# A change to a kernel

A Trainium2 kernel in Tile. Each change is traced through the code before it is run; then its result is given, and at the end why.

## The reference

~~~python
import numpy as np
import jax
import jax.numpy as jnp
def _softmax(x, axis=-1):
    return jax.nn.softmax(x, axis=axis)
def _gelu(x):
    return jax.nn.gelu(x, approximate=True)
def _silu(x):
    return jax.nn.silu(x)
def _sigmoid(x):
    return jax.nn.sigmoid(x)
def _layernorm(x, axis=-1, eps=1e-05):
    m = jnp.mean(x, axis=axis, keepdims=True)
    v = jnp.var(x, axis=axis, keepdims=True)
    return (x - m) / jnp.sqrt(v + eps)
def _scatter_add(tgt, idx, src, axis=0):
    return tgt.at[idx].add(src)
def _segment_sum(src, seg, n):
    return jax.ops.segment_sum(src, seg, n)
kernel_name = 'mk_prb_d1_jaxref_r4_f2f730'
def setup_inputs(seed: int=0):
    np.random.seed(seed)
    _w = jnp.asarray
    def _L0_attn_setup():
        import jax, jax.numpy as jnp
        import numpy as np
        D_MODEL = 256
        N_HEADS = 16
        HEAD_DIM = D_MODEL // N_HEADS
        ROPE_BASE = 10000.0
        def _rope(q, k):
            S, Dh = (q.shape[1], q.shape[-1])
            inv_freq = 1.0 / ROPE_BASE ** (jnp.arange(0, Dh, 2, dtype=jnp.float32) / Dh)
            t = jnp.arange(S, dtype=jnp.float32)
            freqs = jnp.outer(t, inv_freq)
            emb = jnp.concatenate([freqs, freqs], axis=-1)
            cos = jnp.cos(emb)[None, :, None, :]
            sin = jnp.sin(emb)[None, :, None, :]
            def rotate_half(v):
                v1, v2 = (v[..., :Dh // 2], v[..., Dh // 2:])
                return jnp.concatenate([-v2, v1], axis=-1)
            return (q * cos + rotate_half(q) * sin, k * cos + rotate_half(k) * sin)
        key = jax.random.key(seed)
        ks = jax.random.split(key, 5)
        B, S = (1, 1024)
        scale = 1.0 / np.sqrt(D_MODEL)
        x = jax.random.normal(ks[0], (B, S, D_MODEL), dtype=jnp.float32)
        Wq = jax.random.normal(ks[1], (D_MODEL, D_MODEL), dtype=jnp.float32) * scale
        Wk = jax.random.normal(ks[2], (D_MODEL, D_MODEL), dtype=jnp.float32) * scale
        Wv = jax.random.normal(ks[3], (D_MODEL, D_MODEL), dtype=jnp.float32) * scale
        Wo = jax.random.normal(ks[4], (D_MODEL, D_MODEL), dtype=jnp.float32) * scale
        return {'x': x, 'Wq': Wq, 'Wk': Wk, 'Wv': Wv, 'Wo': Wo}
    _L0_attn_in = _L0_attn_setup()
    def _L0_ffn_setup():
        import jax, jax.numpy as jnp
        import numpy as np
        TOPK = 4
        key = jax.random.key(seed)
        ks = jax.random.split(key, 9)
        B, T, D = (4, 512, 256)
        E, H = (32, 128)
        HS = H * TOPK
        s = lambda k, shape, fan: jax.random.normal(k, shape, dtype=jnp.float32) / np.sqrt(fan)
        return {'x': jax.random.normal(ks[0], (B, T, D), dtype=jnp.float32), 'router_w': s(ks[1], (E, D), D), 'router_bias': jnp.zeros((E,), dtype=jnp.float32), 'gate_w': s(ks[2], (E, H, D), D), 'up_w': s(ks[3], (E, H, D), D), 'down_w': s(ks[4], (E, D, H), H), 'sgate_w': s(ks[5], (HS, D), D), 'sup_w': s(ks[6], (HS, D), D), 'sdown_w': s(ks[7], (D, HS), HS)}
    _L0_ffn_in = _L0_ffn_setup()
    _d = {'L0_attn_x': _L0_attn_in['x'], 'L0_attn_Wq': _L0_attn_in['Wq'], 'L0_attn_Wk': _L0_attn_in['Wk'], 'L0_attn_Wv': _L0_attn_in['Wv'], 'L0_attn_Wo': _L0_attn_in['Wo'], 'L0_ffn_router_w': _L0_ffn_in['router_w'], 'L0_ffn_router_bias': _L0_ffn_in['router_bias'], 'L0_ffn_gate_w': _L0_ffn_in['gate_w'], 'L0_ffn_up_w': _L0_ffn_in['up_w'], 'L0_ffn_down_w': _L0_ffn_in['down_w'], 'L0_ffn_sgate_w': _L0_ffn_in['sgate_w'], 'L0_ffn_sup_w': _L0_ffn_in['sup_w'], 'L0_ffn_sdown_w': _L0_ffn_in['sdown_w']}
    _x0 = _d['L0_attn_x']
    _d['L0_attn_x'] = jax.random.normal(jax.random.fold_in(jax.random.key(seed), 1), (16, 512, 256), dtype=_x0.dtype)
    del _x0
    return _d
def reference(L0_attn_x, L0_attn_Wq, L0_attn_Wk, L0_attn_Wv, L0_attn_Wo, L0_ffn_router_w, L0_ffn_router_bias, L0_ffn_gate_w, L0_ffn_up_w, L0_ffn_down_w, L0_ffn_sgate_w, L0_ffn_sup_w, L0_ffn_sdown_w):
    def _L0_attn_ref(x, Wq, Wk, Wv, Wo):
        import jax, jax.numpy as jnp
        import numpy as np
        D_MODEL = 256
        N_HEADS = 16
        HEAD_DIM = D_MODEL // N_HEADS
        ROPE_BASE = 10000.0
        def _rope(q, k):
            S, Dh = (q.shape[1], q.shape[-1])
            inv_freq = 1.0 / ROPE_BASE ** (jnp.arange(0, Dh, 2, dtype=jnp.float32) / Dh)
            t = jnp.arange(S, dtype=jnp.float32)
            freqs = jnp.outer(t, inv_freq)
            emb = jnp.concatenate([freqs, freqs], axis=-1)
            cos = jnp.cos(emb)[None, :, None, :]
            sin = jnp.sin(emb)[None, :, None, :]
            def rotate_half(v):
                v1, v2 = (v[..., :Dh // 2], v[..., Dh // 2:])
                return jnp.concatenate([-v2, v1], axis=-1)
            return (q * cos + rotate_half(q) * sin, k * cos + rotate_half(k) * sin)
        B, S, _ = x.shape
        H, Dh = (N_HEADS, HEAD_DIM)
        q = (x @ Wq.T).reshape(B, S, H, Dh)
        k = (x @ Wk.T).reshape(B, S, H, Dh)
        v = (x @ Wv.T).reshape(B, S, H, Dh)
        q, k = _rope(q, k)
        scale = 1.0 / np.sqrt(Dh)
        scores = jnp.einsum('bqhd,bkhd->bhqk', q, k) * scale
        causal = jnp.triu(jnp.ones((S, S), dtype=bool), k=1)
        scores = jnp.where(causal, -jnp.inf, scores)
        attn = jax.nn.softmax(scores, axis=-1)
        out = jnp.einsum('bhqk,bkhd->bqhd', attn, v).reshape(B, S, H * Dh)
        return out @ Wo.T
    def _L0_ffn_ref(x, router_w, router_bias, gate_w, up_w, down_w, sgate_w, sup_w, sdown_w):
        import jax, jax.numpy as jnp
        import numpy as np
        TOPK = 4
        B, T, D = x.shape
        flat = x.reshape(B * T, D)
        logits = flat.astype(jnp.float32) @ router_w.T + router_bias
        scores = jax.nn.softmax(logits, axis=-1)
        topk_scores, topk_idx = jax.lax.top_k(scores, TOPK)
        topk_scores = topk_scores / jnp.clip(topk_scores.sum(axis=-1, keepdims=True), 1e-12, None)
        h = jax.nn.silu(jnp.einsum('nd,ehd->neh', flat, gate_w)) * jnp.einsum('nd,ehd->neh', flat, up_w)
        expert_out = jnp.einsum('neh,edh->ned', h, down_w)
        sel = jnp.take_along_axis(expert_out, topk_idx[:, :, None], axis=1)
        out = (sel * topk_scores.astype(flat.dtype)[:, :, None]).sum(axis=1)
        out = out + jax.nn.silu(flat @ sgate_w.T) * (flat @ sup_w.T) @ sdown_w.T
        return out.reshape(B, T, D)
    x = L0_attn_x
    xn = _layernorm(x, axis=-1)
    x = x + _L0_attn_ref(xn, L0_attn_Wq, L0_attn_Wk, L0_attn_Wv, L0_attn_Wo) + _L0_ffn_ref(xn, L0_ffn_router_w, L0_ffn_router_bias, L0_ffn_gate_w, L0_ffn_up_w, L0_ffn_down_w, L0_ffn_sgate_w, L0_ffn_sup_w, L0_ffn_sdown_w)
    return x
_drawn_inputs = setup_inputs
def setup_inputs(seed=0):
    import zlib
    import numpy as np
    out = dict(_drawn_inputs(seed))
    spreads = {'L0_ffn_router_bias': (0.0, 0.1)}
    factors = {}
    for name, (base, spread) in spreads.items():
        noise = np.random.default_rng([zlib.crc32(name.encode()), seed]).standard_normal(out[name].shape)
        drawn = base * np.exp(spread * noise) if base else spread * noise
        out[name] = jnp.asarray(drawn.astype(out[name].dtype))
    for name, factor in factors.items():
        out[name] = (out[name] * factor).astype(out[name].dtype)
    return out
~~~

## The kernel

This version passes the check below. Parts that the changes do not touch are left out, as marked.

~~~python
from contextlib import ExitStack
import numpy as np
import concourse.bass as bass
import concourse.tile as tile
from concourse import mybir
from concourse._compat import with_exitstack
from concourse.ap import dram_disjoint_views
from concourse.masks import make_identity
F32 = mybir.dt.float32
BF16 = mybir.dt.bfloat16
F16 = mybir.dt.float16
I32 = mybir.dt.int32
U32 = mybir.dt.uint32
AF = mybir.ActivationFunctionType
ALU = mybir.AluOpType
AX = mybir.AxisListType
PSUM = bass.MemoryType.PSUM
DRAM = bass.MemoryType.DRAM
P = 128
B, S, D = 16, 512, 256
NT = S // P
T = B * NT
NH, DH, HP = 16, 16, 32
NC = NH * HP // P
E, H, TOPK = 32, 128, 4
HS = H * TOPK
HB = 128
BLK, BC = 2 * HB, 2
NBLK = -(-((B * S * TOPK + E * (HB - 1)) // HB) // 2)
NJ = -(-NBLK // P)
XROWS = NBLK * BLK + E * HB
NVIEWS = 8
EPS = 1e-5
MASKED = -1e30
LOWEST = -3e38
ROPE_BASE = 10000.0
LAG = 12
ROUNDS = B * 2 * 10
BLOCKS_Q = [[(0, 2, 0), (0, 0, 384)], [(0, 3, 0)], [(1, 2, 0), (1, 0, 384)], [(0, 1, 0), (1, 1, 256)], [(1, 3, 0)]]
BLOCKS_K = [[(0, 0, 0)], [(0, 1, 0), (0, 3, 384)], [(0, 2, 0), (1, 2, 256)], [(1, 0, 0)], [(1, 1, 0), (1, 3, 384)]]
PLACE_K = {(c, k): (j, col) for j, blocks in enumerate(BLOCKS_K) for c, k, col in blocks}
R_ROUTED = 2 * B + 1
R_SCATTER = R_ROUTED + 3
R_MOE = 130
R_LAST = 302
N_FIRST, N_LATE = 10, 4
N_OVER = 4
EARLY = 1 + (R_MOE - LAG - 30) // 20
W_AT, E_AT, ID_AT, ROW = D, D + TOPK, D + 2 * TOPK, D + 2 * TOPK + 1
@with_exitstack
def block_kernel(ctx: ExitStack, tc, x, wqkv, wo, rope, rw, rb, wexp, sg, su, sd, out):
    nc = tc.nc
    ctx.enter_context(tc.manual_schedule())
    const = ctx.enter_context(tc.tile_pool(name="const", bufs=1))
    dram = ctx.enter_context(tc.tile_pool(name="dram", bufs=1, space=DRAM))
    xs = dram.tile([XROWS, ROW], F32, tag="xs", name="xs")
    moe = [dram.tile([B * S + P, D], F32, tag=f"moe{c}", name=f"moe{c}") for c in range(BC)]
    xt_d = dram.tile([B, P, 2, S], F32, tag="xt_d", name="xt_d")
    xn_d = dram.tile([B, P, NT, ROW], F32, tag="xn_d", name="xn_d")
    att_d = dram.tile([B, 2, P, 2, D], F32, tag="att_d", name="att_d")
    ps_q = ctx.enter_context(tc.tile_pool(name="ps_q", bufs=1, space=PSUM))
    ps_k = ctx.enter_context(tc.tile_pool(name="ps_k", bufs=1, space=PSUM))
    psum = ctx.enter_context(tc.tile_pool(name="psum", bufs=4, space=PSUM))
# ... lines 64 to 66 left out
    ident = const.tile([P, P], F32, tag="ident", name="ident")
    make_identity(nc, ident)
    causal = const.tile([P, S], BF16, tag="causal", name="causal")
# ... lines 70 to 74 left out
    junk = const.tile([P, S], BF16, tag="junk", name="junk")
    tri = const.tile([P, P], BF16, tag="tri", name="tri")
    ones = const.tile([P, P], BF16, tag="ones", name="ones")
# ... lines 78 to 82 left out
    rw_sb = const.tile([P, 2, E], F32, tag="rw", name="rw_sb")
    rb_sb = const.tile([P, E], F32, tag="rb", name="rb_sb")
    sg_sb = const.tile([P, 2, HS], F32, tag="sg", name="sg_sb")
    su_sb = const.tile([P, 2, HS], F32, tag="su", name="su_sb")
    sd_sb = const.tile([P, HS // P, D], F32, tag="sd", name="sd_sb")
    wqkv_sb = const.tile([P, 2, 3 * D], F32, tag="wqkv", name="wqkv_sb")
    wo_sb = const.tile([P, 2, D], F32, tag="wo", name="wo_sb")
    rope_sb = const.tile([P, NT, 2, DH // 2], F32, tag="rope", name="rope_sb")
    def load_weights():
        nc.sync.dma_start(wqkv_sb, wqkv.rearrange("(c p) e -> p c e", p=P))
        nc.sync.dma_start(rope_sb, rope)
        nc.sync.dma_start(rw_sb, rw)
        load(1)
        nc.sync.dma_start(sg_sb, sg.rearrange("(c p) h -> p c h", p=P))
        nc.sync.dma_start(su_sb, su.rearrange("(c p) h -> p c h", p=P))
        nc.sync.dma_start(rb_sb, rb.partition_broadcast(P))
        nc.sync.dma_start(sd_sb, sd.rearrange("(c p) d -> p c d", p=P))
        load(2)
        nc.sync.dma_start(wo_sb, wo.rearrange("(c p) e -> p c e", p=P))
    pos = const.tile([P, T, TOPK], I32, tag="pos", name="pos")
    gaps = const.tile([P, E], I32, tag="gaps", name="gaps")
    where = const.tile([P, NJ, BC], I32, tag="where", name="where")
    def bank(shape, name):
        return psum.tile(shape, F32, tag="m", name=name)
    fixed = ctx.enter_context(tc.tile_pool(name="afix", bufs=1))
    qk = [fixed.tile([P, 2 * NH, HP], F32, tag=f"qk{i}", name=f"qk{i}") for i in range(2)]
    va = [
        [fixed.tile([P, NH, HP], F32, tag=f"va{s}{i}", name=f"va{s}{i}") for i in range(NT)]
        for s in range(2)
    ]
    top = [
        [fixed.tile([P, P], F32, tag=f"top{p}{i}", name=f"top{p}{i}") for i in range(NT)]
        for p in range(2)
    ]
    axts = {}
    def fetch(b):
        axts[b] = fixed.tile([P, 2, S], F32, tag="axt", name=f"axt_{b}", bufs=1)
        nc.sync.dma_start(axts[b], xt_d[b])
    def constant_heads(i):
        nc.vector.memset(qk[i], 0.0)
        chunks = qk[i][:, NH:, :].rearrange("p (k h) e -> p k h e", h=4)
        for c in range(2):
            nc.vector.memset(chunks[:, c::2, :, DH + c : DH + c + 1], -1.0)
    def constant_values(s):
        for i in range(NT):
            nc.gpsimd.memset(va[s][i], 0.0)
            nc.gpsimd.memset(va[s][i][:, :, DH : DH + 1], 1.0)
    def constant_maxima():
        for p in range(2):
            for i in range(NT):
                nc.gpsimd.memset(top[p][i], 0.0)
    work = ctx.enter_context(tc.tile_pool(name="awork", bufs=2))
    stages = {}
    def open_pool(name):
        stages[name] = ctx.enter_context(ExitStack())
        return stages[name].enter_context(tc.tile_pool(name=name, bufs=2, side="right"))
    stores = []
    def half(v, b, i2):
        return v[b][:, 2 * i2 : 2 * i2 + 2, :]
    def issue_stores():
        for dst, tile in stores:
            nc.sync.dma_start(dst, tile)
        stores.clear()
    def load_sum(pool, user, b, i2, att=True):
        parts = []
        att = att and b >= EARLY
        for k in range(BC + att):
            tag = f"{user}{k}"
            parts.append(
                pool.tile(
                    [P, 2, D], F32, tag=tag, name=f"{tag}_{b}_{i2}",
                    bufs=(2 if k else 3) + (user == "sum"),
                )
            )
            nc.sync.dma_start(parts[k], half(moe_v[k], b, i2) if k < BC else att_d[b, i2])
        return parts
    spool = open_pool("shared")
    def shared_steps(b, i2, late, sums, xt=None):
        name = f"{b}_{i2}"
        hold = {"xt": xt}
        def load():
            if xt is not None:
                return
            hold["xt"] = spool.tile([P, 2, 2 * P], F32, tag="sxt", name=f"sxt_{name}", bufs=2)
            nc.sync.dma_start(hold["xt"], xt_d[b][:, :, 2 * i2 * P : 2 * (i2 + 1) * P])
        def gate_up(m):
            if m == 2 and late:
                hold["parts"] = load_sum(sums(), "late", b, i2)
            elif m == 2:
                hold["xr"] = spool.tile([P, 2, D], F32, tag="sxr", name=f"sxr_{name}", bufs=2)
                nc.sync.dma_start(hold["xr"], half(x_v, b, i2))
            if m == 0:
                hold["h"] = spool.tile([P, HS // P, 2 * P], F32, tag="hs", name=f"hs_{name}", bufs=2)
            ps = bank([P, 2, 2 * P], f"psgu_{name}_{m}")
            for u, w in ((0, sg_sb), (1, su_sb)):
                for c in range(2):
                    nc.tensor.matmul(
                        ps[:, u, :], lhsT=w[:, c, m * P : (m + 1) * P], rhs=hold["xt"][:, c, :],
                        start=(c == 0), stop=(c == 1),
                    )
            glu(hold["h"][:, m, :], ps, f"s{name}_{m}")
        def down():
            hold["py"] = bank([P, 2, D], f"psd_{name}")
            down_half(0)
        def down_half(il):
            for m in range(HS // P):
                nc.tensor.matmul(
                    hold["py"][:, il, :], lhsT=hold["h"][:, m, il * P : (il + 1) * P],
                    rhs=sd_sb[:, m, :], start=(m == 0), stop=(m == HS // P - 1),
                )
            if il == 0 and late:
                hold["xr"], *parts = hold["parts"]
                for part in parts:
                    nc.vector.tensor_tensor(hold["xr"], hold["xr"], part, ALU.add)
            if il == 1:
                nc.vector.tensor_tensor(hold["xr"], hold["xr"], hold["py"], ALU.add)
                stores.append((half(out_v if late else moe_v[0], b, i2), hold["xr"]))
        return (
            load,
            [lambda m=m: gate_up(m) for m in range(HS // P)],
            [down, lambda: down_half(1)],
        )
    def glu(dst, ps, name):
        th = spool.tile([P, 2 * P], F32, tag="th", name=f"th_{name}", bufs=2)
        nc.scalar.activation(th, ps[:, 0, :], AF.Tanh, scale=0.5)
        gs = spool.tile([P, 2 * P], F32, tag="gs", name=f"gs_{name}", bufs=2)
        nc.vector.scalar_tensor_tensor(gs, th, 1.0, ps[:, 0, :], ALU.add, ALU.mult)
        nc.vector.scalar_tensor_tensor(dst, gs, 0.5, ps[:, 1, :], ALU.mult, ALU.mult)
    def interleaved_shared(halves, late=False, sums=None, xt=None):
        made = [
            shared_steps(b, i2, late, sums, None if n else xt)
            for n, (b, i2) in enumerate(halves)
        ]
        out = []
        for n in range(len(made) + 1):
            dn = made[n - 1][2] if n else []
            gu = made[n][1] if n < len(made) else []
            if gu:
                def begin(n=n):
                    if n == 0 and not late:
                        made[0][0]()
                    made[n][1][0]()
                def go_on(n=n):
                    if n + 1 < len(made):
                        made[n + 1][0]()
                    made[n][1][2]()
                out.append((1.7, begin))
                out.append((1.7, gu[1]))
            if dn:
                out.append((1.7, dn[0]))
            if gu:
                out.append((1.7, go_on))
            if dn:
                out.append((1.7, dn[1]))
            if gu:
                out.append((1.7, gu[3]))
        return (out, made[0][0]) if late else out
    late_halves = [(b, 1) for b in range(B // 2 - N_LATE, B // 2)]
    early_halves = [(b, i2) for b in range(B) for i2 in range(2) if (b, i2) not in late_halves]
    epool = open_pool("early")
    lpool = open_pool("norm")
    ids = epool.tile([P, T + 1], I32, tag="ids", name="ids", bufs=1)
    nc.gpsimd.iota(ids, pattern=[[P, T + 1]], base=0, channel_multiplier=1)
    iota_e = epool.tile([P, E], F32, tag="iota_e", name="iota_e", bufs=1)
    nc.gpsimd.iota(
        iota_e, pattern=[[1, E]], base=0, channel_multiplier=0,
        allow_small_or_imprecise_dtypes=True,
    )
    power = epool.tile([P, NT], F32, tag="power", name="power", bufs=1)
    nc.gpsimd.memset(power, -0.5)
    minus_one = epool.tile([P, NT], F32, tag="minus_one", name="minus_one", bufs=1)
    nc.gpsimd.memset(minus_one, -1.0)
    cum = [epool.tile([P, E], BF16, tag=f"cum{k}", name=f"cum{k}", bufs=1) for k in range(2)]
    nc.gpsimd.memset(cum[0], 0.0)
    chosen_e = epool.tile([P, T, TOPK], F32, tag="chosen_e", name="chosen_e", bufs=1)
    ranks = epool.tile([P, T, E], F32, tag="ranks", name="ranks", bufs=1)
    norms, xns, xts, logits, chosen, before, wts = {}, {}, {}, {}, {}, {}, {}
    def one_hot(pool, b):
        hot = pool.tile([P, NT, TOPK, E], BF16, tag="hot", name=f"hot_{b}", bufs=1)
        nc.vector.tensor_tensor(
            hot,
            chosen_e[:, b * NT : (b + 1) * NT, :].unsqueeze(3).to_broadcast([P, NT, TOPK, E]),
            iota_e.unsqueeze(1).unsqueeze(1).to_broadcast([P, NT, TOPK, E]),
            ALU.is_equal,
        )
        return hot
    def load(b):
        xns[b] = lpool.tile([P, NT, ROW], F32, tag="xn", name=f"xn_{b}", bufs=5)
        n = NT if b else 1
        for i in range(0, NT, n):
            nc.sync.dma_start(xns[b][:, i : i + n, :D], x_v[b][:, i : i + n, :])
    def norm(b):
        bn = lpool.tile([P, NT, 6], F32, tag="bn", name=f"bn_{b}")
        mv = lpool.tile([P, NT, 2], F32, tag="mv", name=f"mv_{b}")
        rs = lpool.tile([P, NT], F32, tag="rs", name=f"rs_{b}")
        for i in range(NT):
            nc.vector.bn_stats(bn[:, i, :], xns[b][:, i, :D])
            nc.vector.bn_aggr(mv[:, i, :], bn[:, i, :])
            if not b:
                nc.vector.tensor_scalar_add(rs[:, i : i + 1], mv[:, i, 1:2], EPS)
                nc.gpsimd.tensor_tensor(rs[:, i : i + 1], rs[:, i : i + 1], power[:, :1], ALU.pow)
        if b:
            nc.gpsimd.tensor_scalar_add(rs, mv[:, :, 1], EPS)
            nc.gpsimd.tensor_tensor(rs, rs, power, ALU.pow)
            nm = lpool.tile([P, NT], F32, tag="nm", name=f"nm_{b}")
            nc.gpsimd.tensor_tensor(nm, mv[:, :, 0], rs, ALU.mult)
            nc.gpsimd.tensor_scalar_mul(nm, nm, -1.0)
            norms[b] = rs, nm
        else:
            norms[b] = rs, mv
    def apply(b, i):
        rs, nm = norms[b]
        here = xns[b][:, i, :D]
        if b:
            nc.scalar.activation(
                here, here, AF.Identity, bias=nm[:, i : i + 1], scale=rs[:, i : i + 1]
            )
        else:
            nc.vector.tensor_scalar(
                here, here, nm[:, i, 0:1], rs[:, i : i + 1], ALU.subtract, ALU.mult
            )
        if i == NT - 1:
            nc.gpsimd.tensor_copy(
                xns[b][:, :, ID_AT].bitcast(I32), ids[:, b * NT : (b + 1) * NT]
            )
    def turn(b, c):
        if c == 0:
            xts[b] = lpool.tile([P, 2, S], F32, tag="xt", name=f"xt_{b}")
        pt = bank([P, S], f"ptx_{b}_{c}")
        for i in range(NT):
            nc.tensor.transpose(
                pt[:, i * P : (i + 1) * P], xns[b][:, i, c * P : (c + 1) * P], ident
            )
        nc.scalar.copy(xts[b][:, c, :], pt)
        nc.scalar.dma_start(xt_d[b][:, c, :], xts[b][:, c, :])
    def route(b):
        pl = bank([P, P], f"pl_{b}")
        for c in range(2):
            for i in range(NT):
                nc.tensor.matmul(
                    pl[i * E : (i + 1) * E, :], lhsT=rw_sb[:, c, :],
                    rhs=xts[b][:, c, i * P : (i + 1) * P],
                    start=(c == 0), stop=(c == 1), skip_group_check=True,
                )
        lt = lpool.tile([P, P], F32, tag="lt", name=f"lt_{b}", bufs=2)
        nc.scalar.copy(lt, pl)
        logits[b] = lt
    def choose(b):
# ... lines 331 to 333 left out
        lg = lpool.tile([P, NT, E], F32, tag="lg", name=f"lg_{b}")
        nc.vector.tensor_tensor(
            lg, pl, rb_sb.unsqueeze(1).to_broadcast([P, NT, E]), ALU.add
        )
        idx8 = lpool.tile([P, NT, 8], U32, tag="idx8", name=f"idx8_{b}")
        top8 = lpool.tile([P, NT, 8], F32, tag="top8", name=f"top8_{b}")
# ... lines 340 to 345 left out
        wt = wts[b] = lpool.tile([P, NT, TOPK], F32, tag="wt", name=f"wt_{b}")
# ... lines 347 to 350 left out
        two = lpool.tile([P, NT, 2, E], BF16, tag="two", name=f"two_{b}")
        nc.gpsimd.tensor_tensor(two, hot[:, :, 0:2, :], hot[:, :, 2:4, :], ALU.add)
        ch = chosen[b] = lpool.tile([P, NT, E], BF16, tag="chosen", name=f"chosen_{b}")
        nc.gpsimd.tensor_tensor(ch, two[:, :, 0, :], two[:, :, 1, :], ALU.add)
        bf = before[b] = lpool.tile([P, NT, E], BF16, tag="before", name=f"before_{b}")
        nc.gpsimd.tensor_copy(bf[:, 0, :], cum[b % 2])
        for i in range(NT):
            nc.gpsimd.tensor_tensor(
                bf[:, i + 1, :] if i + 1 < NT else cum[(b + 1) % 2],
                bf[:, i, :], ch[:, i, :], ALU.add,
            )
    def rank(b):
# ... lines 363 to 368 left out
        half_sums = lpool.tile([P, NT, 2], F32, tag="half_sums", name=f"half_sums_{b}")
        nc.gpsimd.tensor_tensor(half_sums, wt[:, :, 0:2], wt[:, :, 2:4], ALU.add)
        ssum = lpool.tile([P, NT], F32, tag="ssum", name=f"ssum_{b}")
        nc.gpsimd.tensor_tensor(ssum, half_sums[:, :, 0], half_sums[:, :, 1], ALU.add)
        nc.gpsimd.tensor_scalar_max(ssum, ssum, 1e-12)
        nc.gpsimd.tensor_tensor(ssum, ssum, minus_one, ALU.pow)
# ... lines 375 to 379 left out
    empty = epool.tile([P, ROW], F32, tag="empty", name="empty", bufs=1)
    nc.vector.memset(empty, 0.0)
    nc.gpsimd.tensor_copy(empty[:, ID_AT : ID_AT + 1].bitcast(I32), ids[:, T : T + 1])
    none = epool.tile([P, D], F32, tag="none", name="none", bufs=1)
# ... lines 384 to 387 left out
    def made(shape, name, dtype=F32):
        return epool.tile(shape, dtype, tag=name, name=name, bufs=1)
    total, nblk, tokens_end = made([P, E], "total"), made([P, E], "nblk"), made([P, E], "tokens_end")
    ends = [made([P, E], f"ends{k}") for k in range(2)]
    def count():
        pc = bank([P, E], "pc")
        nc.tensor.matmul(pc, lhsT=ones, rhs=cum[B % 2], start=True, stop=True)
        nc.vector.tensor_copy(total, pc)
    def half_blocks():
        up = made([P, E], "up")
        nc.vector.tensor_scalar_add(up, total, float(HB - 1))
        whole = made([P, E], "whole", I32)
        nc.vector.tensor_copy(whole, up)
        nc.vector.tensor_single_scalar(whole, whole, HB.bit_length() - 1, ALU.arith_shift_right)
        nc.vector.tensor_copy(nblk, whole)
    def first_rows():
        nc.vector.tensor_copy(ends[0], nblk)
        step = 1
        while step < E:
            nc.vector.tensor_copy(ends[1][:, :step], ends[0][:, :step])
            nc.vector.tensor_tensor(
                ends[1][:, step:], ends[0][:, step:], ends[0][:, : E - step], ALU.add
            )
            ends.reverse()
            step *= 2
        first = made([P, E], "first")
        nc.vector.tensor_tensor(first, ends[0], nblk, ALU.subtract)
        nc.vector.tensor_scalar_mul(first, first, float(HB))
        nc.vector.tensor_tensor(tokens_end, first, total, ALU.add)
        pools["first"] = first
    def place(b):
        pool = pools["rows"]
        ts = slice(b * NT, (b + 1) * NT)
        at = pool.tile([P, NT, E], F32, tag="at", name=f"at_{b}", bufs=1)
        nc.vector.tensor_tensor(
            at, ranks[:, ts, :], pools["first"].unsqueeze(1).to_broadcast([P, NT, E]), ALU.add
        )
        picks[b] = one_hot(pool, b), at
    picks = {}
    def placed(b):
        hot, at = picks.pop(b)
        pool = pools["rows"]
        picked = pool.tile([P, NT, TOPK, E], F32, tag="picked", name=f"picked_{b}", bufs=1)
        nc.vector.tensor_tensor(
            picked, hot, at.unsqueeze(2).to_broadcast([P, NT, TOPK, E]), ALU.mult
        )
        ts = slice(b * NT, (b + 1) * NT)
        posf = pool.tile([P, NT, TOPK], F32, tag="posf", name=f"posf_{b}", bufs=2)
        nc.vector.tensor_reduce(posf, picked, AX.X, ALU.add)
        nc.vector.tensor_copy(pos[:, ts, :], posf)
    def reload(b):
        rows[b] = pools["rows"].tile([P, NT, ROW], F32, tag="rows", name=f"rows_{b}", bufs=3)
        nc.sync.dma_start(rows[b], xn_d[b])
        waiting.extend(
            (i * TOPK + j, pos[:, b * NT + i, j : j + 1], rows[b][:, i, :])
            for i in range(NT) for j in range(TOPK)
        )
    def scatter(most):
        for _ in range(min(most, len(waiting))):
            n, index, row = waiting.pop(0)
            nc.gpsimd.indirect_dma_start(
                out=views[n % NVIEWS],
                out_offset=bass.IndirectOffsetOnAxis(ap=index, axis=0),
                in_=row,
                in_offset=None,
            )
    def scatter_empty():
        waiting.extend((e, gaps[:, e : e + 1], empty) for e in range(E))
    def block_tables():
        iota_h, iota_r, iota_n = made([P, NJ * BC], "iota_h"), made([P, E], "iota_r"), made([P, 1], "iota_n")
        for dst, pattern, base, k in (
            (iota_h, [[BC * P, NJ], [1, BC]], 0, BC),
            (iota_r, [[HB, E]], NBLK * BLK, 1),
            (iota_n, [[0, 1]], -HB, 1),
        ):
            nc.gpsimd.iota(
                dst.rearrange("p (j c) -> p j c", c=BC) if dst is iota_h else dst,
                pattern=pattern, base=base, channel_multiplier=k,
                allow_small_or_imprecise_dtypes=True,
            )
        def empty_rows():
            at, is_empty = made([P, E], "at"), made([P, E], "is_empty")
            nc.vector.tensor_scalar(at, ends[0], float(HB), iota_n, ALU.mult, ALU.add)
            nc.vector.tensor_tensor(is_empty, at, tokens_end, ALU.is_ge)
            nc.vector.tensor_tensor(at, at, iota_r, ALU.subtract)
            nc.vector.tensor_tensor(at, at, is_empty, ALU.mult)
            nc.vector.tensor_tensor(at, at, iota_r, ALU.add)
            nc.vector.tensor_copy(gaps, at)
        def experts():
            past = made([P, NJ * BC, E], "past")
            nc.vector.tensor_tensor(
                past,
                ends[0].unsqueeze(1).to_broadcast([P, NJ * BC, E]),
                iota_h.unsqueeze(2).to_broadcast([P, NJ * BC, E]),
                ALU.is_le,
            )
            exp_h = made([P, NJ * BC], "exp_h")
            nc.vector.tensor_reduce(exp_h, past, AX.X, ALU.add)
            nc.vector.tensor_scalar_min(exp_h, exp_h, float(E - 1))
            nc.vector.tensor_copy(where.rearrange("p j c -> p (j c)"), exp_h)
        return [empty_rows, experts]
    def on_sync(ap, most):
        _, values = nc.values_load_multi_w_load_instructions(
            ap, engines=[mybir.EngineType.SP], min_val=0, max_val=most,
            skip_runtime_bounds_check_because="a count cut to the last expert's number",
        )
        return values
    def clear_rows(n):
        nc.sync.dma_start(xs[n * HB : (n + 1) * HB, :], empty)
    def clear(n):
        m = moe[1] if n < T // 4 else moe[n - T // 4]
        n = min(n, T // 4)
        r = 4 if n < T // 4 else 1
        nc.sync.dma_start(
            m[n * 4 * P : (n * 4 + r) * P, :].rearrange("(p r) d -> p r d", p=P),
            none.unsqueeze(1).to_broadcast([P, r, D]),
        )
    def expert_steps(pool):
        w, xb, xt, ht, wrow, ybs, who = {}, {}, {}, {}, {}, {}, {}
        def fetch_rows(n):
            xb[n] = pool.tile([P, BC, ROW], F32, tag="xb", name=f"xb_{n}", bufs=5)
            nc.sync.dma_start(
                xb[n], xs[n * BLK : (n + 1) * BLK, :].rearrange("(c p) d -> p c d", p=P)
            )
        def fetch(n):
            w[n] = pool.tile([P, BC, 3 * D + 1], F32, tag="w", name=f"w_{n}", bufs=4)
            for c, e in enumerate(on_sync(where[n % P : n % P + 1, n // P, :], E - 1)):
                nc.sync.dma_start(w[n][:, c, :], wexp[bass.ds(e * P, P), :])
        def turned(n):
            pt = bank([P, 2, BLK], f"pxt_{n}")
            rows = xb[n]
            for c in range(BC):
                for dc in range(2):
                    nc.tensor.transpose(
                        pt[:, dc, c * P : (c + 1) * P], rows[:, c, dc * P : (dc + 1) * P], ident
                    )
            xt[n] = pool.tile([P, 2, BLK], F32, tag="xbt", name=f"xbt_{n}", bufs=2)
            nc.scalar.copy(xt[n], pt)
        def gate_up(n):
            pg = bank([P, 2, BLK], f"pg_{n}")
            rows = xt.pop(n)
            for u in range(2):
                for c in range(BC):
                    for dc in range(2):
                        at = (2 * u + dc) * H
                        nc.tensor.matmul(
                            pg[:, u, c * HB : (c + 1) * HB], lhsT=w[n][:, c, at : at + H],
                            rhs=rows[:, dc, c * HB : (c + 1) * HB],
                            start=(dc == 0), stop=(dc == 1),
                        )
            ht[n] = pool.tile([P, BLK], F32, tag="ht", name=f"ht_{n}", bufs=2)
            glu(ht[n], pg, f"e{n}")
            four = pool.tile([P, BC, TOPK], F32, tag="four", name=f"four_{n}", bufs=2)
            for c in range(BC):
                nc.vector.scalar_tensor_tensor(
                    four[:, c, :], xb[n][:, c, E_AT : E_AT + TOPK], w[n][:, c, 3 * D :],
                    xb[n][:, c, W_AT : W_AT + TOPK], ALU.is_equal, ALU.mult,
                )
            wrow[n] = pool.tile([P, BC], F32, tag="wrow", name=f"wrow_{n}", bufs=3)
            nc.vector.tensor_reduce(wrow[n], four, AX.X, ALU.add)
            who[n] = pool.tile([P, BC], I32, tag="who", name=f"who_{n}", bufs=6)
            nc.vector.tensor_copy(who[n], xb.pop(n)[:, :, ID_AT].bitcast(I32))
        def down(n):
            py = bank([P, BC, D], f"py_{n}")
            h = ht.pop(n)
            for c in range(BC):
                nc.tensor.matmul(
                    py[:, c, :], lhsT=h[:, c * P : (c + 1) * P], rhs=w[n][:, c, 2 * D : 3 * D],
                    start=True, stop=True,
                )
            w.pop(n)
            yb = pool.tile([P, BC, D], F32, tag="yb", name=f"yb_{n}", bufs=4)
            weight = wrow.pop(n)
            for c in range(BC):
                nc.scalar.mul(yb[:, c, :], py[:, c, :], weight[:, c : c + 1])
            ybs[n] = yb
        def add_up(n):
            yb, at = ybs.pop(n), who.pop(n)
            for c in range(BC):
                nc.gpsimd.indirect_dma_start(
                    out=moe[c],
                    out_offset=bass.IndirectOffsetOnAxis(ap=at[:, c : c + 1], axis=0),
                    in_=yb[:, c, :], in_offset=None, compute_op=ALU.add,
                )
        def first(n):
            if n == -2:
                for k in range(4):
                    fetch_rows(k)
                for k in range(2):
                    fetch(k)
            if 0 <= n + 4 < NBLK and n >= 0:
                fetch_rows(n + 4)
            if 0 <= n + 2 < NBLK and n >= 0:
                fetch(n + 2)
            if 0 <= n - 3 < NBLK:
                add_up(n - 3)
            if 0 <= n < NBLK:
                gate_up(n)
        out = []
        for n in range(-2, NBLK + 3):
            out.append((1.75 if 0 <= n < NBLK else 0.0, lambda n=n: first(n)))
            if 0 <= n + 2 < NBLK:
                out.append((0.45, lambda n=n: turned(n + 2)))
            if 0 <= n - 1 < NBLK:
                out.append((0.9, lambda n=n: down(n - 1)))
        return out
    def combine_steps(pool, halves):
        held = {}
        def load(b, i2):
            held[b, i2] = load_sum(pool, "sum", b, i2)
        def add(b, i2):
            xr, *parts = held.pop((b, i2))
            for part in parts:
                nc.vector.tensor_tensor(xr, xr, part, ALU.add)
            stores.append((half(out_v, b, i2), xr))
        def step(n):
            if n < len(halves):
                load(*halves[n])
            if n > 1:
                add(*halves[n - 2])
        return [lambda n=n: step(n) for n in range(len(halves) + 2)]
    kts, qts, ots, oTs, pes, xrs = {}, {}, {}, {}, {}, {}
    def project(b, i):
        if i == 0:
            kts[b] = work.tile([P, NC, S], F32, tag="kt", name=f"kt_{b}")
            qts[b] = work.tile([P, NC, S], F32, tag="qt", name=f"qt_{b}")
        tok = slice(i * P, (i + 1) * P)
        pqk = bank([P, 2 * D], f"pqk_{b}_{i}")
        for c in range(2):
            nc.tensor.matmul(
                pqk, lhsT=axts[b][:, c, tok], rhs=wqkv_sb[:, c, : 2 * D],
                start=(c == 0), stop=(c == 1),
            )
        half = DH // 2
        pq3 = pqk.rearrange("p (a e) -> p a e", e=half)
        tcos = work.tile([P, 4 * NH, half], F32, tag="tcos", name=f"tcos_{b}_{i}", bufs=1)
        tsin = work.tile([P, 4 * NH, half], F32, tag="tsin", name=f"tsin_{b}_{i}", bufs=1)
        for dst, s in ((tcos, 0), (tsin, 1)):
            nc.vector.tensor_tensor(
                dst, pq3,
                rope_sb[:, i, s, :].unsqueeze(1).to_broadcast([P, 4 * NH, half]),
                ALU.mult,
            )
        c4 = tcos.rearrange("p (h s) e -> p h s e", s=2)
        s4 = tsin.rearrange("p (h s) e -> p h s e", s=2)
        nc.vector.tensor_tensor(
            qk[i % 2][:, :, :half], c4[:, :, 0, :], s4[:, :, 1, :], ALU.subtract
        )
        nc.vector.tensor_tensor(
            qk[i % 2][:, :, half:DH], c4[:, :, 1, :], s4[:, :, 0, :], ALU.add
        )
    def project_v(b, i):
        tok = slice(i * P, (i + 1) * P)
        pv = bank([P, D], f"pv_{b}_{i}")
        for c in range(2):
            nc.tensor.matmul(
                pv, lhsT=axts[b][:, c, tok], rhs=wqkv_sb[:, c, 2 * D :],
                start=(c == 0), stop=(c == 1),
            )
        nc.scalar.copy(va[b % 2][i][:, :, :DH], pv.rearrange("p (h e) -> p h e", e=DH))
    def turn_heads(b, i, dst, h0):
        tok = slice(i * P, (i + 1) * P)
        pt = bank([P, NC, P], f"pt_{b}_{i}_{h0}")
        for c in range(NC):
            nc.tensor.transpose(
                pt[:, c, :],
                qk[i % 2][:, h0 + 4 * c : h0 + 4 * c + 4, :].rearrange("p h e -> p (h e)"),
                ident,
            )
        nc.scalar.copy(dst[b][:, :, tok], pt)
    def scores(r):
        jobs = []
        if r < ROUNDS:
            b, s = divmod(r, 20)
            p, s = divmod(s, 10)
            g0 = 0 if s % 2 == 0 else 2
            sq = ps_q.tile([P, 2, S], F32, tag="q", name=f"sq_{r}")
            jobs.append([
                (sq[:, h, col : col + (i + 1) * P],
                 qts[b][(g0 + h) * HP : (g0 + h) * HP + DH, 2 * p + c, i * P : (i + 1) * P],
                 kts[b][(g0 + h) * HP : (g0 + h) * HP + DH, 2 * p + c, : (i + 1) * P])
                for c, i, col in BLOCKS_Q[s // 2] for h in range(2)
            ])
        if r >= LAG:
            bk, sk = divmod(r - LAG, 20)
            pk, sk = divmod(sk, 10)
            k0 = 2 if sk % 2 == 0 else 0
            st = ps_k.tile([P, 2, S], F32, tag="k", name=f"sk_{r}")
            jobs.append([
                (st[:, h, col : col + S - k * P],
                 kts[bk][(k0 + h) * HP : (k0 + h) * HP + DH + 2, 2 * pk + c, k * P : (k + 1) * P],
                 qts[bk][(k0 + h) * HP : (k0 + h) * HP + DH + 2, 2 * pk + c, k * P :])
                for c, k, col in BLOCKS_K[sk // 2] for h in range(2)
            ])
        for n in range(max(len(job) for job in jobs)):
            for job in jobs:
                if n < len(job):
                    dst, lhsT, rhs = job[n]
                    nc.tensor.matmul(dst, lhsT=lhsT, rhs=rhs, start=True, stop=True)
        if r < ROUNDS:
            for c, i, col in BLOCKS_Q[s // 2]:
                n = (i + 1) * P
                for h in range(2):
                    at = (g0 + h) * HP + DH + c
                    nc.vector.tensor_tensor_reduce(
                        out=junk[:, :n], in0=sq[:, h, col : col + n], in1=causal[:, S - n :],
                        scale=1.0, scalar=LOWEST, op0=ALU.add, op1=ALU.max,
                        accum_out=top[p][i][:, at : at + 1],
                    )
        if r >= LAG:
            j = sk // 2
            pe = work.tile([P, 2, S], F32, tag="pe", name=f"pe_{r}", bufs=8)
            nc.scalar.activation(pe, st, AF.Exp, scale=DH ** -0.5)
            uncut.append((pe, j))
            pes[bk, pk, j, k0 // 2] = pe
    uncut = []
    def cut():
        for pe, j in uncut:
            for _, _, col in BLOCKS_K[j]:
                diag = pe[:, :, col : col + P]
                nc.gpsimd.affine_select(
                    out=diag, in_=diag, compare_op=ALU.is_ge, fill=0.0, base=0,
                    pattern=[[0, 2], [1, P]], channel_multiplier=-1,
                )
        uncut.clear()
    def maxima(b, p):
        pt = bank([P, S], f"pm_{b}_{p}")
        for i in range(NT):
            nc.tensor.transpose(pt[:, i * P : (i + 1) * P], top[p][i], ident)
        dst = qts[b][:, 2 * p : 2 * p + 2, :]
        nc.vector.tensor_tensor(dst, dst, pt.unsqueeze(1).to_broadcast([P, 2, S]), ALU.add)
    pos_o = {}
    def values(b, p, c):
# ... lines 721 to 730 left out
        oc = work.tile([P, S], F32, tag="oc", name=f"oc_{b}_{p}_{c}")
        nc.scalar.copy(oc, po)
        pos_o[b, p, c] = oc
    def normalized(b, p, c):
        oc = pos_o.pop((b, p, c))
        if c == 0:
            ots[b, p] = work.tile([P, NT, P], F32, tag="ot", name=f"ot_{b}_{p}")
# ... lines 738 to 741 left out
        rs = work.tile([P, NT, 4], F32, tag="rs", name=f"rs_{b}_{p}_{c}")
# ... lines 743 to 751 left out
    def turned(b, p):
        ot = ots.pop((b, p))
        pt = bank([P, S], f"pto_{b}_{p}")
        for i in range(NT):
            nc.tensor.transpose(pt[:, i * P : (i + 1) * P], ot[:, i, :], ident)
        oTs[b, p] = work.tile([P, S], F32, tag="oT", name=f"oT_{b}_{p}")
        nc.scalar.copy(oTs[b, p], pt)
    DIRECT = -(-(R_LAST + 3 - LAG - 21) // 20)
    def before_finish(b, i2):
        xrs[b, i2] = load_sum(pools["sums"], "last", b, i2, att=False)
    def finish(b, i2):
# ... lines 763 to 770 left out
        if b < DIRECT:
            xr = work.tile([P, 2, D], F32, tag="xr", name=f"xr_{b}_{i2}", bufs=1)
            nc.scalar.copy(xr, pa)
            stores.append((att_d[b, i2] if b >= EARLY else half(moe_v[1], b, i2), xr))
        else:
            xr, other = xrs.pop((b, i2))
            nc.vector.tensor_tensor(xr, xr, other, ALU.add)
            nc.vector.tensor_tensor(xr, xr, pa, ALU.add)
            stores.append((half(out_v, b, i2), xr))
    events = {}
    def at(r, cost, step):
        events.setdefault(r, []).append((cost, step))
    def routing_steps(it):
# ... lines 784 to 796 left out
        if 3 <= it < B + 3:
            two.append((0.1, lambda: rank(it - 3)))
        return one, two
    for it in range(2, B + 3):
        for k, steps in enumerate(routing_steps(it)):
            for cost, step in steps:
                at(2 * (it - 2) + k, cost, step)
    for b in range(B):
# ... lines 805 to 811 left out
        for i2 in range(2):
            if b >= DIRECT:
                at(20 * b + LAG + 21 + i2, 0.0, lambda b=b, i2=i2: before_finish(b, i2))
            at(20 * b + LAG + 24 + (1 + 4 * i2 if b + 1 < B else i2), 1.75, lambda b=b, i2=i2: finish(b, i2))
        if b + 1 < B:
            at(20 * b + 8, 0.0, lambda b=b: fetch(b + 1))
# ... lines 818 to 824 left out
    for n, (b, i2) in enumerate(late_halves):
# ... lines 826 to 830 left out
    def routed():
        stages.pop("norm").close()
        pools["rows"] = open_pool("rows")
# ... lines 834 to 841 left out
    for b in range(B):
        last = R_SCATTER + b * NT * TOPK * rounds // rows_in_all - 1
        free = [r for r in range(last - 4, last + 1) if r % 20 not in (0, 10, 11, 14, 16, 18)]
        first, second = (max(R_SCATTER, r) for r in free[-2:])
        at(first, 0.0, lambda b=b: place(b))
# ... lines 847 to 857 left out
    def begin_blocks():
        scatter(len(waiting))
        stages.pop("rows").close()
        stages.pop("early").close()
        begin, *steps = expert_steps(open_pool("blocks"))
        fill[:] = [begin, *fill, *steps]
    def begin_sums():
        stages.pop("blocks").close()
        pools["sums"] = open_pool("sums")
        fill.extend(late_steps)
        combine.extend(combine_steps(
            pools["sums"],
            [(b, i2) for b in range(DIRECT) for i2 in range(2) if (b, i2) not in late_halves],
        ))
    load(0)
# ... lines 873 to 903 left out
    for r in range(last):
        if r in starts:
# ... lines 906 to 912 left out
            until = min([n for n in starts if n > r], default=full)
            part = {0: fill[: 6 * N_FIRST], R_ROUTED + 1: fill[:-N_OVER]}.get(r, fill)
            level = (sum(c for c, _ in part) + sum(busy[r:until])) / (until - r)
            owed = 0.0
        cut()
        if r < ROUNDS + LAG:
            scores(r)
        issue_stores()
        owed = owed + level - busy[r] if r < full else 1e9
        todo = list(events.get(r, []))
        while fill and owed > fill[0][0] / 2:
            cost, step = fill.pop(0)
            step()
# ... lines 926 to 928 left out
        for _, step in todo:
            step()
        if combine and r > R_LAST + 3:
            combine.pop(0)()
    for step in combine:
# ... lines 934 to 937 left out
def kernel(**inputs):
# ... lines 939 to 941 left out
    def heads_first(name):
        return given[name].transpose(0, 2, 1).reshape(E, 2, P, H).transpose(0, 2, 1, 3).reshape(E, P, D)
    inv = (1.0 / ROPE_BASE ** (np.arange(0, DH, 2, dtype=np.float32) / DH)).astype(np.float32)
    angle = np.outer(np.arange(S, dtype=np.float32), inv)
# ... lines 946 to 968 left out
    args = [
        nc.dram_tensor(k, v.shape, mybir.dt.from_np(v.dtype), kind="ExternalInput").ap()
        for k, v in arrays.items()
    ]
    out = nc.dram_tensor("out", (B, S, D), F32, kind="ExternalOutput").ap()
    with tile.TileContext(nc) as tc:
        block_kernel(tc, *args, out)
    return run_bass_kernel_spmd(nc, [arrays], core_ids=[0]).results[0]["out"]
~~~

## The check

Each version is built for the chip and then run in the instruction-level simulator with its race detector on. The run must end, and the outputs must be finite and agree with the reference within bounds. A version can fail by a data race, a semaphore race, a deadlock, NaN or inf, wrong values, a read of memory that it has not written, or a refusal by the build. The simulator fills memory that was never written with NaN and refuses most reads of bytes that still belong to an earlier tile. Tile gives a tile its slot at its first write; tiles of one tag take their slots in the order in which the code first writes them, while other ready work may be reordered; a deadlock over slots is found when the kernel is built. The race detector takes semaphore waits and drains, with what follows from them, as order. Queue order serves between TensorE's matmuls and transposes, except in the row-tile case below; on another engine it does not order a compute instruction's write after an earlier compute instruction's read, whatever the distance. It also counts as data races, when nothing orders them, two engines on one PSUM bank and 32-partition quadrant, reads included; two matmuls from different row tiles of one tiling mode into one bank and quadrant; and two Pool instructions in which different Q7 cores both read or both write the same 16 partitions, the cores being counted from each operand's start partition. A wait on an engine's compute instruction covers its earlier compute instructions. Most reads of SBUF or PSUM bytes last written under another tensor's name are refused, padding included.

## Change 1, to the kernel above

~~~diff
--- before.py
+++ after.py
@@ -213,6 +213,8 @@
             shared_steps(b, i2, late, sums, None if n else xt)
             for n, (b, i2) in enumerate(halves)
         ]
+        def ahead(n):
+            return n + 1 < len(made) and (late or n > N_FIRST)
         out = []
         for n in range(len(made) + 1):
             dn = made[n - 1][2] if n else []
@@ -221,9 +223,11 @@
                 def begin(n=n):
                     if n == 0 and not late:
                         made[0][0]()
+                    if ahead(n):
+                        made[n + 1][0]()
                     made[n][1][0]()
                 def go_on(n=n):
-                    if n + 1 < len(made):
+                    if n + 1 < len(made) and not ahead(n):
                         made[n + 1][0]()
                     made[n][1][2]()
                 out.append((1.7, begin))
@@ -597,8 +601,9 @@
             held[b, i2] = load_sum(pool, "sum", b, i2)
         def add(b, i2):
             xr, *parts = held.pop((b, i2))
+            engine = nc.gpsimd if i2 else nc.vector
             for part in parts:
-                nc.vector.tensor_tensor(xr, xr, part, ALU.add)
+                engine.tensor_tensor(xr, xr, part, ALU.add)
             stores.append((half(out_v, b, i2), xr))
         def step(n):
             if n < len(halves):
~~~

### Trace

1. The diff, in order.
 - Hunk 1 adds `ahead(n)`, a test on `made`, `late` and `N_FIRST`.
 - Hunk 2 makes `begin(n)` call `made[n + 1][0]()` before gate_up(0) when `ahead(n)` holds, and skips that call in `go_on`. It touches tag `sxt` (bufs=2), DRAM `xt_d` and the sync queue.
 - Hunk 3 puts the `combine_steps` adds with i2=1 on `nc.gpsimd`. It touches tags `sum0`, `sum1`, `sum2`.
 - No shape, PSUM tile or buffer count changes.

2. Is each half loaded exactly once? There are 32 halves less 4 late ones, so 28 early if one call covers them.
 - n=0..10: `ahead` is false, so `go_on(n)` loads 1..11.
 - n=11: `begin(11)` loads 12, and `go_on(11)` skips.
 - n=26: `begin(26)` loads 27. n=27: `n + 1 < len(made)` is false in both places.
 - Late, with 4 halves: `begin(0)`, `begin(1)`, `begin(2)` load 1, 2, 3. Half 0 keeps the returned loader, whose call site is left out.
 No half is missed or doubled. The two conditions are complements, and the closure names are bound before any step runs.

3. Does the earlier load overwrite an `sxt` tile still in use? The order within n is begin, gate_up(1), down of n-1, go_on with gate_up(2), second down, gate_up(3). At `begin(11)` tile 11 is in one slot and tile 12 takes the slot of tile 10. Tile 10's last reader is gate_up(3) of 10, `out.append((1.7, gu[3]))`, which comes before `begin(11)`. The downs of 10 still to come read `hold["h"]`, not `hold["xt"]`. At `begin(26)` tile 27 takes the slot of 25, likewise finished. Late `begin(1)` takes the slot of late 0, also after its gate_up(3). Two slots suffice, and the write waits for the release.

4. Can that wait lock the sync queue? The DMA waits for PE matmuls emitted earlier. Those need a PSUM bank freed by earlier work and a weight or `sxt` load that precedes this DMA on sync. Every edge points backward in code order, and `manual_schedule` is entered. The sync queue may stall somewhat longer, which costs time only. No cycle is formed.

5. Is `xt_d` written before the moved read? The writes are `nc.scalar.dma_start(xt_d[b][:, c, :], ...)` in `turn`, from batch 1 on driven by routing events at rounds 2*(it-2)+k, with it at most 18, so by round 33 at the latest. The fill list has 4 steps for n=0 and 6 for each later n up to 27, so `begin(10)` is index 58 and `begin(11)` index 64. The pacing from round 0 uses `fill[: 6 * N_FIRST]`, 60 steps. Index 64 therefore lies after that portion, and it reads early half 12, which is (8, 0), from the middle of the batches. `routing_steps` is left out in part, but its printed event rounds end at 33. The old position in `go_on(11)` is only a few steps later. Late halves (4..7, 1) were written far earlier. `n > N_FIRST` closes this.

6. Do the moved early or late reads meet another DRAM write? `xt_d` has no other printed writer. The stores to `moe_v[0]` and `out_v`, and `load_sum` at m == 2, keep their places.

7. Is the Pool add legal? `xr` and every `part` are F32 [P, 2, D] tiles of the SBUF pool `sums`, filled whole by `nc.sync.dma_start(parts[k], ...)`. There is no PSUM operand; PSUM would be forbidden to GpSimd. A plain `tensor_tensor` with ALU.add on F32 is used on Pool elsewhere, and the Trainium skill's GPSIMD page gives it as an ordinary operation.

8. Do consecutive Pool adds race? For att halves there are two adds: xr+=part1, then xr+=part2. The second reads and rewrites xr after the first, on all 128 partitions in both. The GPSIMD page warns that program order does not order different Q7 cores; here core k touches only partitions 16k..16k+15 in each operand, starting at partition 0. Tile also supplies the dependency waits. Neighbours such as `affine_select` in `cut` work on `pe`, another tile.

9. Do the slots and the store follow the Pool write? `stores.append((half(out_v, b, i2), xr))` comes after the adds, so the DMA depends on Pool instead of Vector. `sum0` has 4 slots and `sum1`, `sum2` have 3. `load(n)` reuses `sum1` of n-3, whose add came in step n-1, and `sum0` of n-4, whose add came in step n-2 and whose store `issue_stores` emits in the next round. The final drain loop is left out partly, but the engine choice does not alter its order.

10. Values: the same fp32 additions in the same order. Vector and Pool may contend for the shared port, which is a delay only.

11. Weighing: no fault follows from the printed lines. The riskiest access is the `sxt` load in `begin(n)`, closed by gate_up(3) of n-1 preceding it and by `n > N_FIRST` for `xt_d`. The late call site remains a small uncertainty. The forecast is that this version passes.

Verdict before the run: it passes the check (chance of passing: 90 in 100).

### Result

The version passed the check. It also gave the right result on a Trainium2 chip.

## Why change 1 passed

A near version produced NaN or inf:

~~~text
NonfiniteError: xt_d_65 has 65536 nan elements, 100%
~~~

From that version to this one:

~~~diff
--- before.py
+++ after.py
@@ -214,4 +214,6 @@
             for n, (b, i2) in enumerate(halves)
         ]
+        def ahead(n):
+            return n + 1 < len(made) and (late or n > N_FIRST)
         out = []
         for n in range(len(made) + 1):
@@ -222,8 +224,10 @@
                     if n == 0 and not late:
                         made[0][0]()
-                    if n + 1 < len(made):
+                    if ahead(n):
                         made[n + 1][0]()
                     made[n][1][0]()
                 def go_on(n=n):
+                    if n + 1 < len(made) and not ahead(n):
+                        made[n + 1][0]()
                     made[n][1][2]()
                 out.append((1.7, begin))
~~~

The fragile place is the shared expert's load of `xt_d` in `begin(n)`. Tile orders a read only behind writes that the code has already issued, so a load emitted before `turn(b, c)` has stored that batch finds memory never written. This rule rests on the code and the message.

From n = 1 on, `begin(n)` is step 6n-2 of the early list and `go_on(n)` is step 6n+1, so the move brings a load three steps forward (two for n = 0, steps 0 and 2). In the near version every n moved. Its message counts 65536 NaN elements, 100%; 128 x 2 x 256 = 65536 is exactly one `xt_d[b][:, :, 2 * i2 * P : 2 * (i2 + 1) * P]` read. Which half it was is not named; since the diff puts back only the early loads 1 to 11 and that version passes, it was one of these, fetched before its batch had been stored.

`(late or n > N_FIRST)` returns loads 1 to 11 to `go_on`. The first moved early load is half 12, (8, 0), in `begin(11)`, step 64. That lies beyond the 60 steps of `fill[: 6 * N_FIRST]`, by which pace the rounds up to about `R_ROUTED` = 33 run, and the printed routing events end at round 33. The exact placing of `turn` is left out.

The Pool adds stay ordered: Tile supplies the dependency waits between them, and the store follows them.

The trace in hindsight. Step 5 decided it: it asked who writes `xt_d` before the moved read and closed that with `n > N_FIRST`. Its numbers recount: `begin(10)` 58, `begin(11)` 64, last routing round 33, half 12 = (8, 0). Steps 3 and 9 also recount: two `sxt` slots, four for `sum0`, three for `sum1` and `sum2`.

Step 5 leans on `routing_steps` and the pacing lines, partly left out, and step 2 on the unseen call of the late loader; the pass settles both doubts for this version. The chip run gave the right result too.

To carry over. When a load from a DRAM scratch tile moves earlier in an interleaved step list, compare its new step and round with the round that issues the write of those bytes, for the earliest items first.
